# A change to a kernel

A Trainium2 kernel in raw Bass. Each change is traced through the code before it is run; then its result is given, and at the end why.

## The inputs

The reference program's inputs, by name, type and shape:

~~~text
x: float32 [16, 56, 128]
ctx_1024: float32 [16, 1500, 128]
L0_attn_Wqk_t: float32 [128, 128]
L0_attn_Wv_t: float32 [128, 128]
L0_attn_Wo_t: float32 [128, 128]
L0_attn_tau_t: float32 [16, 1, 1]
L0_attn_Wqk_c: float32 [128, 128]
L0_attn_Wv_c: float32 [128, 128]
L0_attn_Wo_c: float32 [128, 128]
L0_attn_tau_c: float32 [8, 1, 1]
L0_attn_ln1_w: float32 [128]
L0_attn_ln1_b: float32 [128]
L0_attn_ln2_w: float32 [128]
L0_attn_ln2_b: float32 [128]
L0_attn_gamma1: float32 [128]
L0_attn_gamma2: float32 [128]
L0_xattn_wq: float32 [128, 128]
L0_xattn_bq: float32 [128]
L0_xattn_wk: float32 [128, 128]
L0_xattn_bk: float32 [128]
L0_xattn_wv: float32 [128, 128]
L0_xattn_bv: float32 [128]
L0_xattn_wo: float32 [128, 128]
L0_xattn_bo: float32 [128]
L0_ffn_gate_w: float32 [8, 128]
L0_ffn_wg: float32 [8, 512, 128]
L0_ffn_wu: float32 [8, 512, 128]
L0_ffn_wd: float32 [8, 128, 512]
~~~

## The kernel

This version passes the check below. Parts that the changes do not touch are left out, as marked.

~~~python
from contextlib import ExitStack
import numpy as np
import concourse.bass as bass
from concourse import mybir
F32 = mybir.dt.float32
F32R = mybir.dt.float32r
ALU = mybir.AluOpType
ACT = mybir.ActivationFunctionType
AX = mybir.AxisListType
B, N, D, S = 16, 56, 128, 1500
H, DH = 16, 8
CH, CD = 8, 16
E, I = 8, 512
EPS = 1e-5
PAIRS = B // 2
PITCH = 64
HQ = H * N
HALF = HQ // 2
KT, KR = 12, S // 12
KC = 3
KW = S // KC
# ... lines 22 to 27 left out
MATS = ["Wqk_t", "Wv_t", "Wo_t", "Wqk_c", "Wv_c", "Wo_c", "wq", "wk", "wv", "wo0", "wo1", "wo2", "wo3"]
ROWS = ["gamma1", "gamma2", "bv", "bo"]
COLS = ["ln1_w", "ln1_b", "ln2_w", "ln2_b", "bq", "bk", "tau_t", "tau_c"]
class Steps:
    def __init__(self, engine, sem):
        self.engine, self.sem, self.base, self.n = engine, sem, 0, 0
    def mark(self, instruction):
        instruction.then_inc(self.sem, 1)
        self.n += 1
    def wait(self):
        self.engine.wait_ge(self.sem, self.base + self.n)
# ... lines 39 to 47 left out
def shape_constants():
    row = np.arange(128)
    ident = np.eye(128)
    head = (row[:, None] // DH == np.arange(H)[None, :]) * 1.0
# ... lines 52 to 57 left out
    before = np.broadcast_to((np.arange(E)[None, :] < np.arange(E)[:, None]) * 1.0, (128, E, E)).reshape(128, -1)
# ... lines 59 to 65 left out
    return np.concatenate(lots, axis=1), at
def build(nc, x_in, ctx_in, mats_in, rows_in, cols_in, gate_in, consts_in, const_at, wgu_in, wd_in, out):
    ctx = ExitStack()
    with ctx:
        def sb(name, shape, dt=F32):
            return ctx.enter_context(nc.sbuf_tensor(name, shape, dt))
        def sem(name):
            return ctx.enter_context(nc.semaphore(name))
        PS = ctx.enter_context(nc.psum_tensor("PS", [128, 8, 512], F32))
        X = sb("X", [128, PAIRS, D])
# ... lines 76 to 80 left out
        MAT = {n: mats[:, k, :] for k, n in enumerate(MATS)}
        ROW = {n: rows[:, k, :] for k, n in enumerate(ROWS)}
        COL = {n: cols[:, k:k + 1] for k, n in enumerate(COLS)}
        C = {n: consts[:, a:a + w] for n, (a, w) in const_at.items()}
# ... lines 85 to 88 left out
        T = sb("T", [128, PAIRS * 128])
        Tb = T[:, :].rearrange("p (b n) -> p b n", n=PITCH)
# ... lines 91 to 100 left out
        def layernorm(dve, step, number, src, dst):
# ... lines 102 to 104 left out
            step.wait()
# ... lines 106 to 127 left out
        def later(n, first):
            return not isinstance(n, int) or n >= first
# ... lines 130 to 139 left out
        k_ready = sem("k_ready")
# ... lines 141 to 157 left out
        def project_values(pe, b, j, u, c, bank=MISC):
            if c == 0:
                pe.wait_ge(ctx_loaded[j], 16 * (u + 1))
            for t in range(4):
                k0 = KR * (4 * c + t)
                last = nc.tensor.matmul(bank[0:KR, 128 * t:128 * t + 128], ctxT[:, j, k0:k0 + KR], MAT["wv"],
                                        start=True, stop=True)
            last.then_inc(v_projected, 1)
        def read_keys(act, b, j, u, c):
            if c == 0:
                if later(b, 2):
                    act.wait_ge(stack_loaded[j], 16 * STACK_DMAS * u)
                    act.wait_ge(max_scored, QT7 * KC * (b - 1))
            if later(b, 1):
                act.wait_ge(k_lo_ready, KC * (b - 1) + c + 1)
            act.wait_ge(k_projected, KC * b + c + 1)
            k = slice(KW * c, KW * c + KW)
            nc.scalar.activation(k_hi[:, j, k], MISC[:, 0:KW], ACT.Identity, bias=COL["bk"])
            nc.scalar.activation(k_full[:, k], MISC[:, 0:KW], ACT.Identity, bias=COL["bk"]
                                 ).then_inc(k_ready, 1)
        def lower_keys(pool, b, j, u):
            if later(b, 2):
                pool.wait_ge(stack_loaded[j], 16 * STACK_DMAS * u)
            for c in range(KC):
                pool.wait_ge(k_ready, KC * b + c + 1)
                k = slice(KW * c, KW * c + KW)
                nc.gpsimd.tensor_tensor(k_lo[:, j, k], k_full[:, k], k_hi[:, j, k].bitcast(F32), ALU.subtract
                                        ).then_inc(k_lo_ready, 1)
        def read_values(dve, b, j, c, bank=MISC):
            dve.wait_ge(v_projected, KC * b + c + 1)
            if c == 0 and later(b, 2):
                dve.wait_ge(pv_done, KT * (b - 1))
            nc.vector.tensor_tensor(
                values[:, j, 4 * c:4 * c + 4, :, 0:2 * DH],
                bank[0:KR, :].rearrange("p (t g d) -> p t g d", t=4, g=H // 2),
                ROW["bv"][0:KR].rearrange("p (g d) -> p g d", g=H // 2).unsqueeze(1)
                .broadcast_to([KR, 4, H // 2, 2 * DH]), ALU.add).then_inc(v_ready, 1)
        s1 = ExitStack()
        def sb1(name, shape, dt=F32):
            return s1.enter_context(nc.sbuf_tensor(name, shape, dt))
        with s1:
            Z = sb1("Z", [128, PAIRS, D])
            Y = sb1("Y", [128, PAIRS, D])
            qkT = sb1("qkT", [128, PAIRS * 128])
            v_all = sb1("v_all", [N, B, D])
            coef = sb1("coef", [128, 3])
            scaled = sb1("scaled", [128, PAIRS * 128])
            squared = sb1("squared", [128, PAIRS * 128])
            qk_pair = sb1("qk_pair", [128, 2, 128])
            v_pair = sb1("v_pair", [N, 2, 2, D])
            q_block = sb1("q_block", [128, 2, 2, HQ])
            q_square = sb1("q_square", [128, 2, 2, HQ])
            row_max = sb1("row_max", [128, 2, H])
            row_sum = sb1("row_sum", [128, 2, H])
            probs = sb1("probs", [128, 2, HQ])
            probsT = sb1("probsT", [N, 2, H, 128])
# ... lines 214 to 222 stand in the diff
            y_ready = sem("y_ready")
            y_turned = sem("y_turned")
            y_copied = sem("y_copied")
            coef_ready = sem("coef_ready")
# ... lines 227 to 243 left out
            turned = sem("turned")
            turned_copied = [sem("turned_copied_0"), sem("turned_copied_1")]
            pv1_done = sem("pv1_done")
            pv1_copied = sem("pv1_copied")
# ... lines 248 to 255 stand in the diff
            gram_shifted = sem("gram_shifted")
            gram_exp = sem("gram_exp")
            gram_ready = sem("gram_ready")
            mixed = sem("mixed")
# ... lines 260 to 262 left out
            TURN = PS[0:N, 4:6, :]
            HEADS = PS[:, 6, :]
            OUT1 = PS[:, 7, 0:D]
            def batch_block(src, p, e):
                v = src[:, :].rearrange("q (b n) -> q b n", n=PITCH)
                return v[:, bass.ds(2 * p + e, 1), 0:N].broadcast_to([128, H, N])
            def by_head(tile):
                return tile.rearrange("p (h n) -> p h n", n=N)
            HEAD_MASK = C["head"].unsqueeze(2).broadcast_to([128, H, N])
            with nc.Block() as block:
                @block.sync
                def _(sp):
                    sp.dma_start(X[:, :, :], x_in).then_inc(x_loaded, 16)
                    sp.dma_start(consts[:, :], consts_in).then_inc(consts_loaded, 16)
# ... lines 277 to 283 left out
                def _(pool):
# ... lines 285 to 289 left out
                    def blocks(p, j):
                        if later(p, 2):
                            pool.wait_ge(logits_done, p - 1)
                        nc.gpsimd.tensor_tensor(by_head(q_block[:, j, 0, :]), batch_block(scaled, p, 0), HEAD_MASK, ALU.mult)
                        for e in range(2):
                            last = nc.gpsimd.tensor_tensor(by_head(q_square[:, j, e, :]), batch_block(squared, p, e),
                                                           HEAD_MASK, ALU.mult)
                        last.then_inc(blocks_pool, 1)
                    for p in range(3):
                        blocks(p, p % 2)
                    def turn(p, j, u):
# ... lines 301 to 306 stand in the diff
                    nc.gpsimd.memset(values[:, :, :, :, :], 1.0).then_inc(cleared, 1)
                    lower_keys(pool, 1, 1, 0)
                @block.scalar
                def _(act):
                    act.wait_ge(consts_loaded, 48)
                    for c in range(2):
                        act.wait_ge(y_turned, c + 1)
                        nc.scalar.activation(T[:, c * 512:(c + 1) * 512], PS[:, c, :], ACT.Identity,
                                             bias=COL["ln1_b"], scale=COL["ln1_w"]).then_inc(y_copied, 1)
                    for c in range(2):
                        act.wait_ge(qk_projected, c + 1)
                        nc.scalar.copy(qkT[:, c * 512:(c + 1) * 512], PS[:, 2 + c, :]).then_inc(qk_read, 1)
                    act.wait_ge(qk_read, 2)
                    def copy_qk(p, j):
                        if later(p, 2):
                            act.wait_ge(logits_done, p - 1)
                        nc.scalar.copy(qk_pair[:, j, :], qkT[:, bass.ts(p, 128)]).then_inc(qk_copied, 1)
                    def copy_v(p, j):
                        nc.scalar.copy(v_pair[:, j, :, :], v_all[:, bass.ts(p, 2), :]).then_inc(v_copied, 1)
                    def exp(p, j):
                        act.wait_ge(shifted_ready, p + 1)
                        nc.scalar.activation(probs[:, j, :], probs[:, j, :], ACT.Exp).then_inc(exp_ready, 1)
                    copy_qk(0, 0)
                    copy_qk(1, 1)
                    for c in range(4):
                        act.wait_ge(v1_projected, c + 1)
                        nc.scalar.copy(v_all[:, 4 * c:4 * c + 4, :],
                                       PS[0:N, 4 + c, :].rearrange("p (b d) -> p b d", b=4)).then_inc(v_all_ready, 1)
# ... lines 335 to 338 left out
                    def turn(p, j, u):
                        if exists(p + 2, PAIRS):
                            copy_qk(p + 2, j)
                        for a in range(2):
                            act.wait_ge(turned, 2 * p + a + 1)
                            nc.scalar.copy(probsT[:, j, 8 * a:8 * a + 8, :], TURN.rearrange("p a (h n) -> p (a h) n", h=4)
# ... lines 345 to 348 left out
                        nc.scalar.copy(heads_out[:, j, :, :], HEADS.rearrange("p (e n) -> p e n", e=2)
                                       ).then_inc(pv1_copied, 1)
                        if exists(p + 2, PAIRS):
                            copy_v(p + 2, j)
                    pipelined(act, turn, PAIRS)
                    for c in range(KC):
                        read_keys(act, 0, 0, 0, c)
                    for c in range(2):
# ... lines 357 to 375 stand in the diff
                                       PS[:, 2 * c:2 * c + 2, :].rearrange("p a (b d) -> p (a b) d", b=4)
                                       ).then_inc(mixed_copied, 1)
                @block.vector
                def _(dve):
# ... lines 380 to 382 left out
                    step.mark(layernorm(dve, step, 0, X, Z))
                    step.wait()
                    layernorm(dve, step, 1, Z, Y).then_inc(y_ready, 1)
# ... lines 386 to 392 stand in the diff
                    nc.vector.tensor_scalar(scaled[:, :], qkT[:, :], coef[:, 0:1], None, ALU.mult)
                    nc.vector.scalar_tensor_tensor(squared[:, :], qkT[:, :], coef[:, 1:2], qkT[:, :], ALU.mult, ALU.mult
                                                   ).then_inc(scaled_ready, 1)
                    def blocks(p, j):
                        if later(p, 2):
                            dve.wait_ge(logits_done, p - 1)
                        nc.vector.tensor_tensor(by_head(q_block[:, j, 1, :]), batch_block(scaled, p, 1), HEAD_MASK, ALU.mult
# ... lines 400 to 402 left out
                    def shift(p, j):
                        dve.wait_ge(logits_done, p + 1)
                        for a in range(2):
                            last = nc.vector.tensor_reduce(out=row_max[:, j, 8 * a:8 * a + 8], in_=logit_half(j, a),
                                                           axis=AX.X, op=ALU.max)
                        last.then_inc(max_done, 1)
                        dve.wait_ge(max_done, p + 1)
                        if later(p, 2):
                            dve.wait_ge(turned, 2 * (p - 1))
                        for a in range(2):
                            last = nc.vector.tensor_tensor(
                                by_head(probs[:, j, a * HALF:(a + 1) * HALF]), logit_half(j, a),
                                row_max[:, j, 8 * a:8 * a + 8].unsqueeze(2).broadcast_to([128, 8, N]), ALU.subtract)
                        last.then_inc(shifted_ready, 1)
                    def normalise(p, j):
                        dve.wait_ge(exp_ready, p + 1)
                        tile = by_head(probs[:, j, :])
                        nc.vector.tensor_reduce(out=row_sum[:, j, :], in_=tile, axis=AX.X, op=ALU.add).then_inc(sum_done, 1)
# ... lines 421 to 423 left out
                        nc.vector.tensor_tensor(tile, tile, row_sum[:, j, :].unsqueeze(2).broadcast_to([128, H, N]),
                                                ALU.mult).then_inc(probs_ready, 1)
                    nc.vector.tensor_copy(sel[:, 0, :], C["sel_hi"]).then_inc(out1_added, 1)
                    nc.vector.tensor_copy(sel[:, 1, :], C["sel_lo"])
                    nc.vector.tensor_copy(sel[:, 2, :], C["neg_ident"]).then_inc(sel_ready, 1)
                    dve.wait_ge(scaled_ready, 1)
                    for p in range(3):
                        blocks(p, p % 2)
                        if p == 0:
                            dve.wait_ge(weights_loaded, 32)
                            nc.vector.tensor_tensor(wo_scaled[:, 0, :], MAT["Wo_t"], ROW["gamma1"], ALU.mult)
                            step.mark(nc.vector.tensor_tensor(wo_scaled[:, 1, :], MAT["Wo_c"], ROW["gamma2"], ALU.mult))
                            step.wait()
                            for k in range(4):
                                last = nc.vector.tensor_scalar(wo_quarter[:, k, :], wo_scaled[:, 0, :],
                                                               C["quarter"][:, k:k + 1], None, ALU.mult)
# ... lines 440 to 442 left out
                    def add_heads(p):
                        dve.wait_ge(out1_done, p + 1)
                        nc.vector.tensor_tensor(Z[:, bass.ds(p, 1), :], Z[:, bass.ds(p, 1), :], OUT1.unsqueeze(1), ALU.add
                                                ).then_inc(out1_added, 1)
                    def turn(p, j, u):
# ... lines 448 to 451 left out
                        if later(p, 1):
                            add_heads(p - 1)
                        if exists(p + 1, PAIRS):
                            normalise(p + 1, 1 - j)
                    pipelined(dve, turn, PAIRS)
                    add_heads(PAIRS - 1)
# ... lines 458 to 469 stand in the diff
                        dve.wait_ge(gram_done, c + 1)
                        step.mark(nc.vector.scalar_tensor_tensor(
                            part, PS[:, 2 * c:2 * c + 2, :].rearrange("p a (b d) -> p (a b) d", b=4), coef[:, 2:3], mask,
                            ALU.mult, ALU.add))
                        step.wait()
                        step.mark(nc.vector.tensor_reduce(out=gmax[:, 8 * c:8 * c + 8], in_=part, axis=AX.X, op=ALU.max))
                        step.wait()
                        nc.vector.tensor_tensor(part, part, gmax[:, 8 * c:8 * c + 8].unsqueeze(2).broadcast_to([128, 8, D]),
                                                ALU.subtract).then_inc(gram_shifted, 1)
                    for c in range(2):
                        part, total = gram[:, 8 * c:8 * c + 8, :], gsum[:, 8 * c:8 * c + 8]
                        dve.wait_ge(gram_exp, c + 1)
                        step.mark(nc.vector.tensor_reduce(out=total, in_=part, axis=AX.X, op=ALU.add))
                        step.wait()
                        step.mark(nc.vector.reciprocal(total, total))
                        step.wait()
                        nc.vector.tensor_tensor(part, part, total.unsqueeze(2).broadcast_to([128, 8, D]), ALU.mult
# ... lines 487 to 490 left out
                    for c in range(2):
                        dve.wait_ge(outc_done, c + 1)
                        nc.vector.tensor_tensor(X[:, 4 * c:4 * c + 4, :], X[:, 4 * c:4 * c + 4, :],
# ... lines 494 to 498 left out
                def _(pe):
                    def turn_tokens():
                        for c in range(2):
                            for p in range(4):
                                last = nc.tensor.transpose(PS[:, c, 128 * p:128 * p + 128], Y[:, 4 * c + p, :], C["ident"])
# ... lines 504 to 508 left out
                    for c in range(2):
                        pe.wait_ge(y_copied, c + 1)
                        nc.tensor.matmul(PS[:, 2 + c, :], MAT["Wqk_t"], T[:, c * 512:(c + 1) * 512], start=True, stop=True
                                         ).then_inc(qk_projected, 1)
                    for b in range(B):
                        mm = nc.tensor.matmul(PS[0:N, 4 + b // 4, 128 * (b % 4):128 * (b % 4) + 128], Tb[:, b, 0:N],
                                              MAT["Wv_t"], start=True, stop=True)
                        if b % 4 == 3:
                            mm.then_inc(v1_projected, 1)
# ... lines 518 to 536 left out
                    def turn_probs(p, j, a):
                        for h in range(8):
                            last = nc.tensor.transpose(PS[0:N, 4 + h // 4, 128 * (h % 4):128 * (h % 4) + 128],
                                                       probs[:, j, (8 * a + h) * N:(8 * a + h + 1) * N], C["ident"])
                        last.then_inc(turned, 1)
                    def attend(p, j):
# ... lines 543 to 545 left out
                        for e in range(2):
                            for k in range(4):
                                last = nc.tensor.matmul(
                                    PS[32 * k:32 * k + 32, 6, 256 * e:256 * e + 256], v_pair[:, j, e, 32 * k:32 * k + 32],
                                    probsT[:, j, 4 * k:4 * k + 4, PITCH * e:PITCH * e + PITCH], start=True, stop=True)
                        last.then_inc(pv1_done, 1)
                    def project_heads(p, j):
# ... lines 553 to 556 left out
                        for k in range(4):
                            for e in range(2):
                                last = nc.tensor.matmul(PS[PITCH * e:PITCH * e + PITCH, 7, 0:D],
                                                        heads_out[:, j, e, PITCH * k:PITCH * k + PITCH], wo_quarter[:, k, :],
# ... lines 561 to 568 left out
                    def turn(p, j, u):
                        if later(p, 1):
# ... lines 571 to 582 left out
                    def first_keys(b):
                        for c in range(KC):
                            if b == 0 and c == 0:
                                pe.wait_ge(out1_added, PAIRS + 1)
                            else:
                                pe.wait_ge(k_ready, KC * b + c)
                            project_keys(pe, b, b, 0, c)
                    first_keys(0)
# ... lines 591 to 612 stand in the diff
                        project_values(pe, 0, 0, 0, c, (SPARE, MISC)[c])
                    for c in range(2):
                        pe.wait_ge(gram_ready, c + 1)
                        for g in range(8 * c, 8 * c + 8):
                            last = nc.tensor.matmul(PS[:, g // 4, 128 * (g % 4):128 * (g % 4) + 128], gram[:, g, :],
                                                    wo_scaled[:, 1, :], start=True, stop=True)
                        last.then_inc(mixed, 1)
                    pe.wait_ge(mixed_copied, 2)
                    pe.wait_ge(vc_ready, 2)
                    for c in range(2):
                        for p in range(4 * c, 4 * c + 4):
# ... lines 624 to 630 stand in the diff
        s2 = ExitStack()
        def sb2(name, shape, dt=F32):
            return s2.enter_context(nc.sbuf_tensor(name, shape, dt))
        with s2:
            MAX_SLOTS = [3, 2, 2, 2, 2, 2, 2, 2, 2, 2, 0, 0]
# ... lines 636 to 641 stand in the diff
            STACK_DMAS = 3 * GROUPS
            q_all = sb2("q_all", [128, B * PITCH])
            Y2 = q_all[:, :].rearrange("p (a d) -> p a d", a=PAIRS)
            q_hi = sb2("q_hi", [128, B * PITCH], F32R)
            q_lo = sb2("q_lo", [128, B * PITCH], F32R)
            k_stack = sb2("k_stack", [SHIFT_ROW + 1, 2, GROUPS, S], F32R)
            q_block_hi = sb2("q_block_hi", [128, 2, HQ], F32R)
            q_block_lo = sb2("q_block_lo", [128, 2, HQ], F32R)
            q_stack = sb2("q_stack", [128, 2, HQ], F32R)
            chunk_max = sb2("chunk_max", [128, QT7, KC])
            P = sb2("P", [KR, 3, HQ])
            ones_row = P[:, :, :].rearrange("p a n -> p (a n)")[0:1, 0:S]
            heads_sum = sb2("heads_sum", [128, 4 * N])
            heads_out2 = sb2("heads_out2", [128, 4 * N])
# ... lines 656 to 662 left out
            q_blocks = sem("q_blocks")
            q_selected = sem("q_selected")
            q_stacked = sem("q_stacked")
            max_taken = sem("max_taken")
# ... lines 667 to 675 left out
            OSUM = PS[:, 6, 0:4 * N]
            with nc.Block() as block:
                @block.sync
                def _(sp):
                    def load_stack(b, j):
                        if isinstance(b, int) and b < 2:
                            sp.wait_ge(k_lo_ready, KC * (b + 1))
# ... lines 683 to 694 left out
                    def period(b, j, u):
                        if exists(b + 2, B):
                            sp.wait_ge(cleared, 1)
                            sp.wait_ge(v_projected, KC * (b + 1))
                            load_ctx(sp, b + 2, j)
                        if exists(b + 1, B):
                            load_stack(b + 1, 1 - j)
                    pipelined(sp, period, B)
                @block.gpsimd
                def _(pool):
                    nc.gpsimd.memset(ones_row, 1.0).then_inc(ones_ready, 1)
                    layernorm_power(pool, 3)
# ... lines 707 to 716 stand in the diff
                    def period(b, j, u):
                        if exists(b + 2, B):
                            pool.wait_ge(q_selected, 2 * (b + 1))
                            blocks(b + 2, j)
                            lower_keys(pool, b + 2, j, u + 1)
                    pipelined(pool, period, B)
                @block.scalar
                def _(act):
                    for c in range(2):
                        act.wait_ge(y2_turned, c + 1)
                        nc.scalar.copy(T[:, c * 512:(c + 1) * 512], PS[:, c, :]).then_inc(y2_copied, 1)
                    def stack_queries(b, j, a):
                        if a == 0 and later(b, 2):
                            act.wait_ge(s_done, KT * (b - 1))
                        act.wait_ge(q_selected, 2 * b + a + 1)
                        nc.scalar.copy(q_stack[:, j, a * HALF:(a + 1) * HALF], MISC[:, 0:HALF]).then_inc(q_stacked, 1)
                    def exps(b, t):
                        act.wait_ge(s_done, KT * b + t + 1)
                        if later(b, 1) or t >= 3:
                            act.wait_ge(pv_done, KT * b + t - 2)
                        nc.scalar.activation(P[:, t % 3, :].rearrange("p (a n) -> p a n", a=2),
                                             PS[0:KR, 2 * (t % 2):2 * (t % 2) + 2, 0:HALF], ACT.Exp).then_inc(p_ready, 1)
                    def copy_sums(b):
                        act.wait_ge(pv_done, KT * (b + 1))
                        act.wait_ge(o_scaled, b + 1)
                        nc.scalar.copy(heads_sum[:, :], OSUM).then_inc(o_copied, 1)
                    for a in range(2):
                        stack_queries(0, 0, a)
                    def period(b, j, u):
                        for t in range(KT):
                            exps(b, t)
                            if exists(b + 2, B) and t in KEY_SLOTS:
                                read_keys(act, b + 2, j, u + 1, KEY_SLOTS.index(t))
                            if exists(b + 1, B) and t in STACK_SLOTS:
                                stack_queries(b + 1, 1 - j, STACK_SLOTS.index(t))
                            if t == 0 and later(b, 1):
                                copy_sums(b - 1)
                    pipelined(act, period, B)
                    copy_sums(B - 1)
                @block.vector
                def _(dve):
                    step = steps_of["dve"].again(dve)
                    layernorm(dve, step, 3, X, Y2).then_inc(y2_ready, 1)
                    dve.wait_ge(y2_ready, 1)
                    nc.vector.tensor_tensor(X[:, :, :], X[:, :, :], ROW["bo"].unsqueeze(1).broadcast_to([128, PAIRS, D]),
                                            ALU.add).then_inc(o_scaled, 1)
                    dve.wait_ge(q_projected, 2)
                    step.mark(nc.vector.tensor_scalar(q_all[:, :].rearrange("p (a n) -> p a n", a=2), PS[:, 2:4, :],
                                                      COL["bq"], DH ** -0.5, ALU.add, ALU.mult))
                    step.wait()
                    step.mark(nc.vector.tensor_copy(q_hi[:, :], q_all[:, :]))
                    step.wait()
                    nc.vector.tensor_tensor(q_lo[:, :], q_all[:, :], q_hi[:, :].bitcast(F32), ALU.subtract
                                            ).then_inc(q_split, 1)
# ... lines 771 to 777 stand in the diff
                        dve.wait_ge(max_taken, QT7 * KC * b + tiles.stop * KC)
                        if later(b, 1):
                            dve.wait_ge(q_selected, 2 * b)
                        nc.vector.tensor_reduce(out=max_col[:, tiles, SHIFT_ROW], in_=chunk_max[:, tiles, :], axis=AX.X,
                                                op=ALU.max).then_inc(max_ready, 1)
                    def take_chunks(b, j, chunks):
                        for n in chunks:
                            take_max(b, j, n)
                            for a in range(2):
                                if n == HALF_TILES[a].stop * KC - 1:
                                    join_max(b, a)
                    def invert(b, a):
                        half = slice(2 * N * a, 2 * N * a + 2 * N)
                        dve.wait_ge(den_done, b + 1)
                        nc.vector.reciprocal(heads_out2[:, half], MISC[:, half]).then_inc(den_inverted, 1)
                    def scale_heads(b):
                        dve.wait_ge(den_inverted, 2 * b + 2)
                        nc.vector.tensor_tensor(heads_out2[:, :], heads_out2[:, :], heads_sum[:, :], ALU.mult
                                                ).then_inc(o_scaled, 1)
                    def residual(b, j, u):
                        dve.wait_ge(out_done, b + 1)
                        r = slice(PITCH * j, PITCH * j + N)
                        nc.vector.tensor_tensor(X[r, bass.ds(u, 1), :], X[r, bass.ds(u, 1), :],
                                                MISC[r, 0:D].unsqueeze(1), ALU.add).then_inc(x2_ready, 1)
                    take_chunks(0, 0, range(QT7 * KC))
                    def period(b, j, u):
                        for t in range(KT):
                            first, rest = max_chunks(t)
                            if exists(b + 1, B):
# ... lines 807 to 809 left out
                            if later(b, 1):
# ... lines 811 to 816 left out
                            if exists(b + 1, B):
                                take_chunks(b + 1, 1 - j, rest)
                    pipelined(dve, period, B)
                    for a in range(2):
                        invert(B - 1, a)
                    scale_heads(B - 1)
                    residual(B - 1, 1, PAIRS - 1)
                @block.tensor
                def _(pe):
                    pe.wait_ge(y2_ready, 1)
                    for c in range(2):
                        for p in range(4):
                            last = nc.tensor.transpose(PS[:, c, 128 * p:128 * p + 128], Y2[:, 4 * c + p, :], C["ident"])
                        last.then_inc(y2_turned, 1)
                    for c in range(2):
                        pe.wait_ge(y2_copied, c + 1)
                        nc.tensor.matmul(PS[:, 2 + c, :], MAT["wq"], T[:, c * 512:(c + 1) * 512], start=True, stop=True
                                         ).then_inc(q_projected, 1)
                    released = [None]
                    def shared_bank(after):
                        if released[0]:
                            pe.wait_ge(*released[0])
# ... lines 839 to 852 stand in the diff
                        nc.tensor.matmul(MISC[:, 0:HALF], sel[:, 0, :], q_block_hi[:, j, cols_], start=True, stop=False)
                        c0, c1 = a * HALF, (a + 1) * HALF
                        for t in range(QT7):
# ... lines 856 to 861 left out
                    def scores(b, j, u, t):
# ... lines 863 to 865 left out
                        if later(b, 1) or t >= 2:
                            pe.wait_ge(p_ready, KT * b + t - 1)
                        if t == KT - 1 and exists(b + 2, B):
                            pe.wait_ge(k_lo_ready, KC * (b + 3))
                        for g in range(GROUPS):
                            o = g % 2 * GH * N
                            last = nc.tensor.matmul(PS[0:KR, 2 * (t % 2) + g // 2, o:o + GH * N],
                                                    k_stack[:, j, g, KR * t:KR * t + KR],
                                                    q_stack[0:SHIFT_ROW + 1, j, g * GH * N:(g + 1) * GH * N],
                                                    start=True, stop=True)
                        last.then_inc(s_done, 1)
                    def weigh(b, j, t):
                        pe.wait_ge(p_ready, KT * b + t + 1)
                        if t == 0:
                            if later(b, 1):
                                pe.wait_ge(o_copied, b)
                            pe.wait_ge(v_ready, KC * (b + 1))
                        for r in range(2):
                            for k in range(4):
                                g = 4 * r + k
                                last = nc.tensor.matmul(PS[32 * k:32 * k + 32, 6, 2 * N * r:2 * N * r + 2 * N],
                                                        values[:, j, t, g, :], P[:, t % 3, 2 * N * g:2 * N * g + 2 * N],
# ... lines 888 to 890 left out
                    def denominators(b):
                        pe.wait_ge(o_copied, b + 1)
                        shared_bank((den_inverted, 2 * b + 2))
                        nc.tensor.matmul(MISC[:, 0:4 * N], C["den"], heads_sum[:, :], start=True, stop=True
                                         ).then_inc(den_done, 1)
                    def project_out(b, j):
                        pe.wait_ge(o_scaled, b + 2)
                        shared_bank((x2_ready, b + 1))
                        for n in range(4):
                            last = nc.tensor.matmul(MISC[PITCH * j:PITCH * j + N, 0:D], heads_out2[:, N * n:N * n + N],
                                                    MAT[f"wo{n}"], start=(n == 0), stop=(n == 3))
# ... lines 902 to 945 left out
        with s3:
# ... lines 947 to 991 left out
            with nc.Block() as block:
                @block.sync
                def _(sp):
# ... lines 995 to 1015 left out
                    sp.dma_start(out, X[:, :, :]).then_inc(stored, 16)
# ... lines 1017 to 1032 left out
                def _(act):
                    for c in range(2):
                        act.wait_ge(y3_turned, c + 1)
                        nc.scalar.copy(T_hi[:, 8 * c:8 * c + 8, :], PS[:, c, :].rearrange("p (b n) -> p b n", n=PITCH))
                        nc.scalar.copy(T[:, c * 512:(c + 1) * 512], PS[:, c, :]).then_inc(y3_copied, 1)
                    def round_weights(e, j, u):
# ... lines 1039 to 1041 left out
                        nc.scalar.copy(w_hi[:, j, :], w_gate_up[:, j, :]).then_inc(w_rounded, 1)
                    round_weights(0, 0, 0)
                    act.wait_ge(route_shifted, 1)
                    nc.scalar.activation(weight[:, :, :], weight[:, :, :], ACT.Exp).then_inc(route_exp, 1)
# ... lines 1046 to 1056 left out
                def _(dve):
                    step = steps_of["dve"].again(dve)
                    dve.wait_ge(x2_ready, B)
                    layernorm(dve, step, 4, X, Y3).then_inc(y3_ready, 1)
                    dve.wait_ge(y3_copied, 2)
                    nc.vector.tensor_tensor(T_lo[:, :, :], Tb, T_hi[:, :, :].bitcast(F32), ALU.subtract).then_inc(t_split, 1)
                    dve.wait_ge(routed, 1)
                    step.mark(nc.vector.tensor_copy(logit[:, :, :], PS[:, 2, 0:PAIRS * E].rearrange("p (a e) -> p a e", e=E)))
                    step.wait()
# ... lines 1066 to 1070 left out
                    step.wait()
# ... lines 1072 to 1075 left out
                    step.wait()
                    step.mark(nc.vector.tensor_tensor(beats[:, :, :, :], beats[:, :, :, :], ties[:, :, :, :], ALU.add))
                    step.wait()
                    step.mark(nc.vector.tensor_reduce(out=rank[:, :, :], in_=beats[:, :, :, :], axis=AX.X, op=ALU.add))
                    step.wait()
# ... lines 1081 to 1083 left out
                    step.wait()
                    step.mark(nc.vector.tensor_reduce(out=weight_sum[:, :], in_=weight[:, :, :], axis=AX.X, op=ALU.add))
                    step.wait()
                    step.mark(nc.vector.reciprocal(weight_sum[:, :], weight_sum[:, :]))
                    step.wait()
                    step.mark(nc.vector.tensor_tensor(weight[:, :, :], weight[:, :, :],
                                                      weight_sum[:, :].unsqueeze(2).broadcast_to([128, PAIRS, E]), ALU.mult))
                    step.wait()
# ... lines 1092 to 1202 left out
    got = run_bass_kernel_spmd(nc, [arrays], core_ids=[0]).results[0]["out"]
# ... lines 1204 to 1207 left out
~~~

## The check

Each version is built for the chip and then run in the instruction-level simulator with its race detector on. The run must end, and the outputs must be finite and agree with the reference within bounds. A version can fail by a data race, a semaphore race, a deadlock, NaN or inf, wrong values, a read of memory that it has not written, or a refusal by the build. The simulator fills memory that was never written with NaN and refuses most reads of bytes that still belong to an earlier tile. The race detector takes semaphore waits and drains, with what follows from them, as order. Queue order serves between TensorE's matmuls and transposes, except in the row-tile case below; on another engine it does not order a compute instruction's write after an earlier compute instruction's read, whatever the distance. It also counts as data races, when nothing orders them, two engines on one PSUM bank and 32-partition quadrant, reads included; two matmuls from different row tiles of one tiling mode into one bank and quadrant; and two Pool instructions in which different Q7 cores both read or both write the same 16 partitions, the cores being counted from each operand's start partition. A wait on an engine's compute instruction covers its earlier compute instructions. Most reads of SBUF or PSUM bytes last written under another tensor's name are refused, padding included.

## Change 1, to the kernel above

~~~diff
--- before.py
+++ after.py
@@ -214,9 +214,8 @@
             heads_out = sb1("heads_out", [128, 2, 2, 4 * PITCH])
             wo_quarter = sb1("wo_quarter", [128, 4, D])
             wo_scaled = sb1("wo_scaled", [128, 2, D])
-            qk2 = sb1("qk2", [128, PAIRS, D])
-            qk_c = sb1("qk_c", [128, PAIRS, D])
-            negsq_c = sb1("negsq_c", [128, PAIRS, D])
+            gram_left = sb1("gram_left", [128, B, D])
+            gram_right = sb1("gram_right", [128, B, D])
             gram = sb1("gram", [128, B, D])
             gmax = sb1("gmax", [128, B])
             gsum = sb1("gsum", [128, B])
@@ -248,8 +247,9 @@
             out1_done = sem("out1_done")
             out1_added = sem("out1_added")
             qkc_projected = sem("qkc_projected")
-            qkc_ready = sem("qkc_ready")
-            squares_c = sem("squares_c")
+            right_ready = sem("right_ready")
+            left_ready = sem("left_ready")
+            left_filled = sem("left_filled")
             vc_projected = sem("vc_projected")
             vc_ready = sem("vc_ready")
             gram_done = sem("gram_done")
@@ -301,6 +301,8 @@
                         if exists(p + 3, PAIRS):
                             blocks(p + 3, 1 - j)
                     pipelined(pool, turn, PAIRS)
+                    nc.gpsimd.memset(gram_left[PITCH // 2:PITCH, :, :], 0.0)
+                    nc.gpsimd.memset(gram_left[PITCH:2 * PITCH, :, :], -0.5).then_inc(left_filled, 1)
                     layernorm_power(pool, 2)
                     nc.gpsimd.memset(max_col[:, :, :].bitcast(F32), 0.0)
                     lower_keys(pool, 0, 0, 0)
@@ -357,19 +359,23 @@
                         act.wait_ge(y_turned, c + 3)
                         nc.scalar.activation(T[:, c * 512:(c + 1) * 512], PS[:, c, :], ACT.Identity,
                                              bias=COL["ln2_b"], scale=COL["ln2_w"]).then_inc(y_copied, 1)
-                    for c in range(2):
+                    for c in range(4):
                         act.wait_ge(qkc_projected, c + 1)
-                        nc.scalar.copy(qk_c[:, 4 * c:4 * c + 4, :],
-                                       PS[:, 2 + c, :].rearrange("p (b d) -> p b d", b=4)).then_inc(qkc_ready, 1)
+                        r = slice(0, PITCH)
+                        nc.scalar.copy(gram_right[r, 4 * c:4 * c + 4, :], PS[r, 2 + c, :].rearrange("p (b d) -> p b d", b=4))
+                        r = slice(PITCH, 2 * PITCH)
+                        nc.scalar.activation(gram_right[r, 4 * c:4 * c + 4, :],
+                                             PS[r, 2 + c, :].rearrange("p (b d) -> p b d", b=4), ACT.Square
+                                             ).then_inc(right_ready, 1)
                     for c in range(2):
                         act.wait_ge(vc_projected, c + 1)
-                        nc.scalar.copy(qkT[:, c * 512:(c + 1) * 512], PS[:, 4 + c, :]).then_inc(vc_ready, 1)
+                        nc.scalar.copy(qkT[:, c * 512:(c + 1) * 512], PS[:, 6 + c, :]).then_inc(vc_ready, 1)
                     for c in range(KC):
                         read_keys(act, 1, 1, 0, c)
-                    for c in range(2):
-                        act.wait_ge(gram_shifted, c + 1)
-                        nc.scalar.activation(gram[:, 8 * c:8 * c + 8, :], gram[:, 8 * c:8 * c + 8, :], ACT.Exp
-                                             ).then_inc(gram_exp, 1)
+                        if c < 2:
+                            act.wait_ge(gram_shifted, c + 1)
+                            nc.scalar.activation(gram[:, 8 * c:8 * c + 8, :], gram[:, 8 * c:8 * c + 8, :], ACT.Exp
+                                                 ).then_inc(gram_exp, 1)
                     for c in range(2):
                         act.wait_ge(mixed, c + 1)
                         nc.scalar.copy(gram[:, 8 * c:8 * c + 8, :],
@@ -386,7 +392,7 @@
                     dve.wait_ge(consts_loaded, 48)
                     nc.vector.tensor_scalar(coef[:, 0:1], COL["tau_t"], 2.0 / DH ** 0.5, None, ALU.mult)
                     nc.vector.tensor_scalar(coef[:, 1:2], COL["tau_t"], -1.0 / DH ** 0.5, None, ALU.mult)
-                    nc.vector.tensor_scalar(coef[:, 2:3], COL["tau_c"], 1.0 / N ** 0.5, None, ALU.mult
+                    nc.vector.tensor_scalar(coef[:, 2:3], COL["tau_c"], 2.0 / N ** 0.5, None, ALU.mult
                                             ).then_inc(coef_ready, 1)
                     dve.wait_ge(coef_ready, 1)
                     dve.wait_ge(qk_read, 2)
@@ -458,12 +464,11 @@
                     dve.wait_ge(out1_added, PAIRS + 1)
                     layernorm(dve, step, 2, Z, Y).then_inc(y_ready, 1)
                     step.mark(nc.vector.tensor_tensor(X[:, :, :], X[:, :, :], Z[:, :, :], ALU.add))
-                    for c in range(2):
-                        dve.wait_ge(qkc_ready, c + 1)
-                        tiles = slice(4 * c, 4 * c + 4)
-                        nc.vector.tensor_scalar(qk2[:, tiles, :], qk_c[:, tiles, :], 2.0, None, ALU.mult)
-                        nc.vector.scalar_tensor_tensor(negsq_c[:, tiles, :], qk_c[:, tiles, :], -1.0, qk_c[:, tiles, :],
-                                                       ALU.mult, ALU.mult).then_inc(squares_c, 1)
+                    dve.wait_ge(left_filled, 1)
+                    for c in range(4):
+                        dve.wait_ge(qkc_projected, c + 1)
+                        nc.vector.tensor_copy(gram_left[0:N, 4 * c:4 * c + 4, :],
+                                              PS[0:N, 2 + c, :].rearrange("p (b d) -> p b d", b=4)).then_inc(left_ready, 1)
                     mask = C["block"].unsqueeze(1).broadcast_to([128, 8, D])
                     for c in range(2):
                         part = gram[:, 8 * c:8 * c + 8, :]
@@ -591,22 +596,26 @@
                     pe.wait_ge(y_ready, 2)
                     turn_tokens()
                     pe.wait_ge(y_copied, 4)
-                    for p in range(PAIRS):
-                        mm = nc.tensor.matmul(PS[:, 2 + p // 4, 128 * (p % 4):128 * (p % 4) + 128],
-                                              T[:, 128 * p:128 * p + 128], MAT["Wqk_c"], start=True, stop=True)
-                        if p % 4 == 3:
+                    for b in range(B):
+                        twice = Tb[:, b, :].unsqueeze(1).broadcast_to([128, 2, PITCH])
+                        mm = nc.tensor.matmul(PS[:, 2 + b // 4, 128 * (b % 4):128 * (b % 4) + 128], twice, MAT["Wqk_c"],
+                                              start=True, stop=True)
+                        if b % 4 == 3:
                             mm.then_inc(qkc_projected, 1)
-                    for c in range(2):
-                        nc.tensor.matmul(PS[:, 4 + c, :], MAT["Wv_c"], T[:, c * 512:(c + 1) * 512], start=True, stop=True
+                    pe.wait_ge(k_ready, KC)
+                    for c in range(2):
+                        nc.tensor.matmul(PS[:, 6 + c, :], MAT["Wv_c"], T[:, c * 512:(c + 1) * 512], start=True, stop=True
                                          ).then_inc(vc_projected, 1)
-                    pe.wait_ge(squares_c, 2)
-                    for e in range(2):
-                        for p in range(PAIRS):
-                            r = slice(PITCH * e, PITCH * e + N)
-                            o = PS[:, 2 * e + p // 4, 128 * (p % 4):128 * (p % 4) + 128]
-                            nc.tensor.matmul(o, qk2[r, p, :], qk_c[r, p, :], start=True, stop=False)
-                            last = nc.tensor.matmul(o, C["ones"][r, :], negsq_c[r, p, :], start=False, stop=True)
-                        last.then_inc(gram_done, 1)
+                    for b in range(B):
+                        if b % 4 == 0:
+                            pe.wait_ge(right_ready, b // 4 + 1)
+                            pe.wait_ge(left_ready, b // 4 + 1)
+                        r = slice(0, PITCH + N)
+                        mm = nc.tensor.matmul(PS[:, b // 4, 128 * (b % 4):128 * (b % 4) + 128], gram_left[r, b, :],
+                                              gram_right[r, b, :], start=True, stop=True)
+                        if b % 8 == 7:
+                            mm.then_inc(gram_done, 1)
+                    pe.wait_ge(vc_ready, 2)
                     first_keys(1)
                     pe.wait_ge(k_ready, 2 * KC)
                     for c in range(2):
@@ -624,7 +633,8 @@
                             for e in range(2):
                                 last = nc.tensor.matmul(
                                     PS[PITCH * e:PITCH * e + PITCH, 4 + c, 128 * (p % 4):128 * (p % 4) + 128],
-                                    qkT[:, 128 * p + PITCH * e:128 * p + PITCH * e + PITCH], gram[:, 8 * e + p, :], start=True, stop=True)
+                                    qkT[:, 128 * p + PITCH * e:128 * p + PITCH * e + PITCH], gram[:, 2 * p + e, :],
+                                    start=True, stop=True)
                         last.then_inc(outc_done, 1)
                     pe.wait_ge(v_ready, 1)
                     project_values(pe, 0, 0, 0, 2, SPARE)
@@ -636,6 +646,8 @@
             KEY_SLOTS, VALUE_SLOTS, STACK_SLOTS, DEN_SLOT, OUT_SLOT = [0, 2, 4], [1, 3, 5], [8, 10], 6, 9
             HALF_TILES = [slice(0, -(-HALF // 128)), slice(-(-HALF // 128), QT7)]
             assert sum(MAX_SLOTS) == QT7 * KC
+            def max_bank(b, j, n):
+                return 4 + (j + n) % 2 if later(b, 1) else n % 6
             def max_chunks(t):
                 n = list(range(sum(MAX_SLOTS[:t]), sum(MAX_SLOTS[:t + 1])))
                 return n[:1], n[1:]
@@ -707,10 +719,10 @@
                     def blocks(b, j):
                         for part, dst in ((q_hi, q_block_hi), (q_lo, q_block_lo)):
                             q = part[:, :].bitcast(F32).rearrange("p (b n) -> p b n", n=PITCH)[:, bass.ds(b, 1), 0:N]
-                            last = nc.gpsimd.tensor_tensor(dst[:, j, :].rearrange("p (h n) -> p h n", h=H),
-                                                           q.broadcast_to([128, H, N]),
-                                                           C["head"].unsqueeze(2).broadcast_to([128, H, N]), ALU.mult)
-                        last.then_inc(q_blocks, 1)
+                            nc.gpsimd.tensor_tensor(dst[:, j, :].rearrange("p (h n) -> p h n", h=H),
+                                                    q.broadcast_to([128, H, N]),
+                                                    C["head"].unsqueeze(2).broadcast_to([128, H, N]), ALU.mult
+                                                    ).then_inc(q_blocks, 1)
                     pool.wait_ge(q_split, 1)
                     blocks(0, 0)
                     blocks(1, 1)
@@ -771,7 +783,7 @@
                     def take_max(b, j, n):
                         dve.wait_ge(max_scored, QT7 * KC * b + n + 1)
                         nc.vector.tensor_reduce(out=chunk_max[:, n // KC, n % KC:n % KC + 1],
-                                                in_=PS[:, 4 + (j + n) % 2, 0:KW], axis=AX.X, op=ALU.max
+                                                in_=PS[:, max_bank(b, j, n), 0:KW], axis=AX.X, op=ALU.max
                                                 ).then_inc(max_taken, 1)
                     def join_max(b, a):
                         tiles = HALF_TILES[a]
@@ -839,14 +851,17 @@
                         released[0] = after
                     def max_scores(b, j, n):
                         if n == 0:
-                            pe.wait_ge(q_blocks, b + 1)
+                            pe.wait_ge(q_blocks, 2 * b + 1)
                             pe.wait_ge(k_ready, KC * (b + 1))
-                        if later(b, 1) or n >= 2:
+                        if later(b, 1):
                             pe.wait_ge(max_taken, QT7 * KC * b + n - 1)
+                        elif n >= 6:
+                            pe.wait_ge(max_taken, n - 5)
                         t, c = n // KC, n % KC
-                        nc.tensor.matmul(PS[:, 4 + (j + n) % 2, 0:KW], q_block_hi[:, j, 128 * t:128 * t + 128],
+                        nc.tensor.matmul(PS[:, max_bank(b, j, n), 0:KW], q_block_hi[:, j, 128 * t:128 * t + 128],
                                          k_hi[:, j, KW * c:KW * c + KW], start=True, stop=True).then_inc(max_scored, 1)
                     def select_queries(b, j, a):
+                        pe.wait_ge(q_blocks, 2 * b + 2)
                         pe.wait_ge(max_ready, 2 * b + a + 1)
                         shared_bank((q_stacked, 2 * b + a + 1))
                         cols_ = slice(a * HALF, (a + 1) * HALF)
~~~

### Trace

1. Hunks in order.
 - s1 buffers: `qk2`, `qk_c`, `negsq_c` give way to `gram_left`, `gram_right`, each [128, 16, 128].
 - Semaphores: `qkc_ready`, `squares_c` give way to `right_ready`, `left_ready`, `left_filled`.
 - Pool: two memsets of `gram_left`, partitions 32:64 and 64:128.
 - ACT: four trips reading PS banks 2 to 5 into `gram_right`; `vc` copies move to banks 6, 7; the gram exps are placed inside the key loop.
 - DVE: `coef[:, 2:3]` doubles; four copies from banks 2 to 5 into `gram_left`.
 - PE: per-batch projection with `twice`, `vc` to banks 6, 7, one gram matmul per batch, a `vc_ready` wait.
 - PE: `gram[:, 2 * p + e, :]` in the mix-out matmul.
 - s2: `max_bank` uses banks 0 to 5 for b = 0; `q_blocks` counts twice per b; the waits follow.

2. Does the new gram formula match the old? Old: 2·q·q − Σq², scaled 1/√N. New: rows 0:56 give Σ q[n,d1]q[n,d2]; rows 64:120 give −0.5·Σq[n,d2]², and `r = slice(0, PITCH + N)` is 0:120, so 56 square rows. Scaled 2/√N, this equals the old value. Rows 56:64 of `gram_left` are 0 from the memset of 32:64, since the DVE copy ends at 56. `gram_right` rows 56:64 come from padding columns of T, which the old 128-column projection also used. The values agree.

3. Is each row of the new tensors written under its own name before the matmul? `gram_left` 0:56 by DVE, 56:64 and 64:128 by Pool; the DVE waits `left_filled` 1, and the second memset's increment covers the first. `gram_right` 0:64 by copy and 64:128 by Square; the second carries `right_ready`. PE waits `right_ready` and `left_ready` at b//4 + 1: b=0 waits 1, b=8 waits 3, b=12 waits 4. Covered. Writes of rows 32:56 by Pool then DVE are ordered by the same `left_filled`.

4. The projection's stationary operand `Tb[:, b, :].unsqueeze(1).broadcast_to([128, 2, PITCH])` has 128 columns with a step of 0 in a free dimension. Partitions still come from dim 0, as the Trainium skill's SBUF page requires. Output row 64+n then holds token n again. Four batches fill 512 fp32 of one bank, and b = 3, 7, 11, 15 give `qkc_projected` 1 to 4. Counts match both readers.

5. Who reads banks 2 to 5 after that? ACT, trip c: `act.wait_ge(qkc_projected, c + 1)` then `nc.scalar.copy(gram_right[r, ...], PS[r, 2 + c, :]...)` with r = 0:64, then Square on rows 64:128. DVE, trip c: `dve.wait_ge(qkc_projected, c + 1)` then `nc.vector.tensor_copy(gram_left[0:N, ...], PS[0:N, 2 + c, :]...)`. At c=0 both engines read bank 2, quadrants 0 and 1, after the same value 1. Does anything order one after the other?

6. Candidates for that order. `right_ready` is waited on only by PE in the printed lines; `left_ready` likewise only by PE. `left_filled` comes from Pool's memsets, which do not depend on ACT's copy. The DVE's earlier `step` mark on X and Z is its own. ACT has no wait on a DVE semaphore between `y_copied` and these four trips. PE waits `right_ready` 1 and `left_ready` 1 only after all 16 projections, so it orders neither reader. The same holds at c=1 (bank 3), c=2 (bank 4) and c=3 (bank 5). The ACT copy and DVE copy of bank 2 are unordered. The check counts two engines on one bank and quadrant, reads included. The Trainium skill's PSUM page also states that a ScalarE read with a VectorE read raises `PSUM_COLLISION` even when both are reads. The removed code had only ACT read these banks, DVE working from the SBUF copy `qk_c`.

7. Before those reads: `pe.wait_ge(y_copied, 4)` follows ACT's earlier reads of TURN (banks 4, 5), and `y_ready` 2 follows DVE's reads of the logits. The projection's writes are ordered. Banks 6 and 7 for `vc`: `pe.wait_ge(k_ready, KC)` follows ACT's key reads, and ACT's earlier HEADS reads; `out1_added` closed OUT1. MISC and SPARE definitions are left out.

8. Gram matmuls write banks 0 to 3. Bank 2 is written at b=8 after `right_ready` 3 and `left_ready` 3, so both readers of bank 2 are finished. Banks 0 and 1 were last read by ACT under `y_copied` 4. No conflict here.

9. Deadlock around the interleaved exps? ACT: `read_keys(1, 1, 0, 0)` needs `k_projected` 4 and `k_lo_ready` 1. PE reaches `first_keys(1)` after the gram matmuls and `vc_ready` 2, which ACT has already given. `gram_shifted` 1 needs `gram_done` 1, given at b=7 before `first_keys(1)`. PE's next key waits `k_ready` 4, given before that exp. Everything progresses.

10. Pool's new memsets start at partitions 32 and 64. Counted from the start, core 0 writes 32:48 in the first, while in the preceding full-height `q_square` write core 2 has 32:48, with no wait printed just before. The bytes differ, yet the check's clause speaks of the same 16 partitions. That could be a second data race.

11. Batch order: the gram index is now b = 2p + e, matching the T columns at 128p + 64e. `gram_done` at b = 7 and 15 matches `part` slices of 8 and banks 2c, 2c+1.

12. `max_bank`, b=0: n=6 reuses bank 0 and waits `max_taken` 1; n=20 uses bank 2 and waits 15, covering n=14. At b=1, n=0 uses bank 5, last used by n=17, with wait 20. Scores into banks 0 to 3 need `q_stacked`, behind `max_ready` and so all maxima. `q_blocks`: hi then lo gives 2b+1 and 2b+2; the select waits 2b+2. Closed.

13. Weighing: s1 grows by 4 KiB per partition, and the SBUF total cannot be formed. The arithmetic and waits for completion hold. The unordered ACT and DVE reads of PSUM banks 2 to 5, quadrants 0 and 1, stand on every schedule, since no semaphore path joins them. The forecast is a data race reported first at bank 2.

Verdict before the run: it fails with a data race (chance of passing: 3 in 100).

### Result

The version was refused by the build.

~~~text
AssertionError: matmul: the stationary operand (lhsT) lowers to [[1024, 128], [0, 2], [1, 64]], which must be a [K, M] pattern with exactly one free dimension (got 3 dims including the partition dim); slice or rearrange lhsT so its free dims merge (the compiler back end: "RHS AP can only have one free dimension")
  line 1217, in kernel: program(nc, arrays)
  line 1211, in program: build(nc, const_at=shape_constants()[1], out=out, **args)
  line 503, in build: @block.tensor
  line 601, in _: mm = nc.tensor.matmul(PS[:, 2 + b // 4, 128 * (b % 4):128 * (b % 4) + 128], twice, MAT["Wqk_c"],
~~~

## Trying a fix

The build refuses `twice` as `lhsT`: it lowers to [[1024, 128], [0, 2], [1, 64]], so 128 partitions carry two free dimensions where one is allowed. The line with `broadcast_to([128, 2, PITCH])` set it off; a step of 0 cannot merge with a step of 1. Tokens must still reach rows 0:64 and 64:128. Two matmuls with plain `Tb[:, b, :]`, one per half, supply that without another buffer; the second carries the increment. Two faults stand behind it. Steps 5 and 6 found ACT and DVE unordered on banks 2 to 5: DVE must wait `right_ready`. Step 10 suspected Pool's memsets at partitions 32 and 64, which pair Q7 cores differently from full-height instructions: both must start at 0, with a wait between overlapping writes.

~~~diff
--- before.py
+++ after.py
@@ -302,6 +302,7 @@
                             blocks(p + 3, 1 - j)
                     pipelined(pool, turn, PAIRS)
-                    nc.gpsimd.memset(gram_left[PITCH // 2:PITCH, :, :], 0.0)
-                    nc.gpsimd.memset(gram_left[PITCH:2 * PITCH, :, :], -0.5).then_inc(left_filled, 1)
+                    nc.gpsimd.memset(gram_left[:, :, :], -0.5).then_inc(left_filled, 1)
+                    pool.wait_ge(left_filled, 1)
+                    nc.gpsimd.memset(gram_left[0:PITCH, :, :], 0.0).then_inc(left_filled, 1)
                     layernorm_power(pool, 2)
                     nc.gpsimd.memset(max_col[:, :, :].bitcast(F32), 0.0)
@@ -465,7 +466,7 @@
                     layernorm(dve, step, 2, Z, Y).then_inc(y_ready, 1)
                     step.mark(nc.vector.tensor_tensor(X[:, :, :], X[:, :, :], Z[:, :, :], ALU.add))
-                    dve.wait_ge(left_filled, 1)
+                    dve.wait_ge(left_filled, 2)
                     for c in range(4):
-                        dve.wait_ge(qkc_projected, c + 1)
+                        dve.wait_ge(right_ready, c + 1)
                         nc.vector.tensor_copy(gram_left[0:N, 4 * c:4 * c + 4, :],
                                               PS[0:N, 2 + c, :].rearrange("p (b d) -> p b d", b=4)).then_inc(left_ready, 1)
@@ -598,7 +599,8 @@
                     pe.wait_ge(y_copied, 4)
                     for b in range(B):
-                        twice = Tb[:, b, :].unsqueeze(1).broadcast_to([128, 2, PITCH])
-                        mm = nc.tensor.matmul(PS[:, 2 + b // 4, 128 * (b % 4):128 * (b % 4) + 128], twice, MAT["Wqk_c"],
-                                              start=True, stop=True)
+                        for e in range(2):
+                            mm = nc.tensor.matmul(
+                                PS[PITCH * e:PITCH * e + PITCH, 2 + b // 4, 128 * (b % 4):128 * (b % 4) + 128],
+                                Tb[:, b, :], MAT["Wqk_c"], start=True, stop=True)
                         if b % 4 == 3:
                             mm.then_inc(qkc_projected, 1)
~~~

Each stationary operand now has one free dimension of 64, and outputs at partitions 0 and 64 follow the form of `project_heads`. `right_ready` c + 1 puts DVE's read after both ACT reads of the bank, and ACT's four trips need nothing from DVE, so no cycle arises. The build had passed the s1 allocations, so their space suffices. The risk left is in left-out lines: the bank of `SPARE`, the waits before `scores`, and padding rows that must be finite. A pass is likely. Chance of passing: 80 in 100.

The patched version passed the check.

The pass confirms that one-run operands cure the refusal. It tested neither the DVE wait nor the Pool hunk alone, and nothing ran on a chip. ACT and DVE give up overlapping reads within a bank, and Pool writes rows 0:64 twice. Two "must" claims are too strong: "DVE must wait `right_ready`" (ACT could wait on `left_ready` instead) and "both must start at 0" (waits could order the original memsets). "ACT's four trips need nothing from DVE" is also too strong: through PE's `qkc_projected` they need DVE's `y_ready` 2, but DVE gives that before its new wait, so there is still no cycle.

## Why change 1 failed

The rule comes from the build's message: a matmul's stationary operand has one partition dimension and one free dimension. These two free dimensions would merge only if the outer step equalled the inner step times the inner count, which would be 64 here. Before the change, `T[:, 128 * p:128 * p + 128]` was one run and met the rule, because the two batches of a pair lie side by side.

On a chip. The build refuses this version, so no program exists and nothing reaches a chip.

The trace in hindsight. Step 4 went wrong. It noted "128 columns with a step of 0 in a free dimension" and went on to "Partitions still come from dim 0", taking a sound partition dimension for a legal stationary operand. The printed stationary operands of the passing code, such as `T[:, 128 * p:128 * p + 128]` and `ctxT[:, j, k0:k0 + KR]`, are single runs, while multi-dimensional views such as `probsT[:, j, 4 * k:4 * k + 4, ...]` are moving operands.

Steps 5 and 6 hold by the printed waits: ACT and DVE read quadrants 0 and 1 of banks 2 to 5 with no order between them, which the check counts as a data race. The refusal came before any run could report it, so the forecast of step 13, a reported data race, was wrong about how this version fails. The patched version orders DVE after `right_ready`. Its Pool memsets both start at partition 0, with a wait between them. Whether step 10 was a race was not run by itself.

To carry over. When a change passes a broadcast, sliced or rearranged view as a matmul's stationary operand, write out its steps and counts and check that the free dimensions merge into one; a repeat by step 0 in front of a run does not.
